# A change to a kernel

A Trainium2 kernel in Tile for eight cores. Each change is traced through the code before it is run; then its result is given, and at the end why.

## The inputs

From the reference program:

~~~python
kernel_name = 'mk_sandwich_d1_jaxref_r8_02f88b'
~~~

The reference program's inputs, by name, type and shape, before any split over the cores:

~~~text
L0_attn_x: bfloat16 [8, 512, 128]
L0_attn_W_in: bfloat16 [128, 128]
L0_attn_W_router: bfloat16 [4, 128]
L0_attn_W_kv: bfloat16 [256, 128]
L0_attn_W_beta: bfloat16 [128, 128]
L0_attn_b_beta: bfloat16 [4, 32]
L0_attn_W_q: bfloat16 [32, 128]
L0_attn_W_out: bfloat16 [128, 32]
L0_ffn_w1_w: bfloat16 [512, 128]
L0_ffn_w1_s: bfloat16 [512]
L0_ffn_w2_w: bfloat16 [512, 128]
L0_ffn_w2_s: bfloat16 [512]
L0_ffn_h1_w: bfloat16 [512, 512]
L0_ffn_h1_s: bfloat16 [512]
L0_ffn_h2_w: bfloat16 [512, 512]
L0_ffn_h2_s: bfloat16 [512]
L0_ffn_w3_w: bfloat16 [128, 512]
L0_ffn_w3_s: bfloat16 [128]
~~~

## The kernel

This version passes the check below.

~~~python
import numpy as np
import concourse.bass as bass
from concourse import mybir
from contextlib import ExitStack
dt = mybir.dt
A = mybir.AluOpType
F = mybir.ActivationFunctionType
AX = mybir.AxisListType.X
T = 512
NB = 4
NS = 32
WS = [112, 112, 112, 112, 64]
WO = [0, 112, 224, 336, 448]
NW = len(WS)
WM = max(WS)
G = 4
PC = 28
f32, f16, bf16 = dt.float32, dt.float16, dt.bfloat16
def input_shard_spec():
    return {"L0_attn_x": (("core_a", "core_b", "hbm"), None, None)}
def _const(nc, pool, name, arr):
    arr = np.ascontiguousarray(arr, dtype=np.float32)
    src = nc.inline_tensor(arr)
    t = pool.tile(list(arr.shape), f32, name=name)
    nc.gpsimd.dma_start(t[:], src[:])
    return t
def kernel(tc, ins, outs):
    nc = tc.nc
    x_in = ins["L0_attn_x"]
    g = lambda k: ins[k][:]
    V, S, PE, GP, SP = nc.vector, nc.scalar, nc.tensor, nc.gpsimd, nc.sync
    with ExitStack() as es:
        cst = es.enter_context(tc.sbuf_pool(name="cst", bufs=1))
        big = es.enter_context(tc.sbuf_pool(name="big", bufs=1))
        dram = es.enter_context(tc.tile_pool(name="dram", bufs=1, space=bass.MemoryType.DRAM))
        sps = es.enter_context(tc.psum_pool(name="sps", bufs=1))
        mps = es.enter_context(tc.psum_pool(name="mps", bufs=3))
        hps = es.enter_context(tc.psum_pool(name="hps", bufs=1))
        qps = es.enter_context(tc.psum_pool(name="qps", bufs=1))
        rps = [sps.tile([128, 512], f32, name=f"ps{k}")[:, 0:NS] for k in range(2)]
        def bank(dtype=f32):
            return mps.tile([128, 2048 // (4 if dtype == f32 else 2)], dtype, name="bank")
        p128 = np.arange(128)
        cc0 = 128
        misc = np.zeros((128, 128 + 112 + 116 + 1 + 16), np.float32)
        misc[:, 0:128] = np.eye(128)
        misc[:112, 128:240] = np.arange(112)[:, None] <= np.arange(112)[None, :]
        misc[:, 240:356] = np.arange(116)[None, :] + 1
        misc[:, 356] = p128
        misc[:, 357:373] = (np.arange(4)[None, :] < np.arange(4)[:, None]).reshape(1, 16)
        miscf = _const(nc, cst, "miscf", misc)
        ident = miscf[:, 0:128]
        iotap = miscf[:, 356:357]
        trimask = miscf[:, 357:373]
        m16 = cst.tile([128, 356], f16, name="m16")
        V.tensor_copy(m16[:], miscf[:, 0:356])
        ident16 = m16[:, 0:128]
        tri16 = m16[:, 128:240]
        iota1 = m16[:, 240:356]
        identb = cst.tile([128, 128], bf16, name="identb")
        V.tensor_copy(identb[:], ident)
        Mt = [big.tile([128, WM // 2, 2, 128], f16, name=f"M{h}") for h in range(2)]
        hist = big.tile([128, WM + 1, NS], f16, name="hist")
        histT = big.tile([128, 128, NS], f16, name="histT")
        Slast = big.tile([128, NS], f16, name="Slast")
        xres = big.tile([WM, NW, 128], bf16, name="xres")
        woT = big.tile([128, 128], f32, name="woT")
        w1s = big.tile([128, 1, 512], f16, name="w1s")
        w2s = big.tile([128, 1, 512], f16, name="w2s")
        h1s = big.tile([128, 4, 512], f16, name="h1s")
        h2s = big.tile([128, 4, 512], f16, name="h2s")
        w3s = big.tile([128, 4, 128], f16, name="w3s")
        wkvT = big.tile([128, NB, 64], bf16, name="wkvT")
        wbT = big.tile([128, 128], bf16, name="wbT")
        bb = big.tile([128, 128], bf16, name="bb")
        qtok = big.tile([WM, NW, NS], f32, name="qtok")
        smh = big.tile([WM, NW, NB], f32, name="smh")
        act = big.tile([WM, NW, NB], f16, name="act")
        uw16 = big.tile([WM, NW, NB], f16, name="uw16")
        xtok = big.tile([WM, NW, 128], f16, name="xtok")
        mine = big.tile([WM, NW, 128], bf16, name="mine")
        halfm = big.tile([128, 4], f32, name="halfm")
        neghalf = big.tile([128, 4], f32, name="neghalf")
        V.memset(halfm[:], 0.5)
        V.memset(neghalf[:], -0.5)
        scrA = [dram.tile([NB, W, 2, NS], f16, name=f"scrA{w}") for w, W in enumerate(WS)]
        scrB = [dram.tile([NB, W, 2, NS], f16, name=f"scrB{w}") for w, W in enumerate(WS)]
        hd = [dram.tile([128, 128, NS], f16, name=f"hd{k}") for k in range(2)]
        def rsqrt(pool, var, P, n, nm, eps=1e-5):
            v = pool.tile([128, n], f32, name=nm + "v")
            r = pool.tile([128, n], f32, name=nm + "r")
            V.tensor_scalar(v[0:P], var, eps, None, op0=A.add)
            GP.tensor_tensor(r[0:P], v[0:P], neghalf[0:P, 0:n], op=A.pow)
            return r
        with tc.sbuf_pool(name="pro", bufs=1) as pro:
            xs = pro.tile([128, 4, 128], bf16, name="xs")
            SP.dma_start(out=xs[:], in_=x_in[0].rearrange("(c p) d -> p c d", p=128))
            wnat = pro.tile([128, 5, 128], bf16, name="wnat")
            S.dma_start(out=wnat[:, 0], in_=g("L0_attn_W_in")[:, :])
            S.dma_start(out=wnat[:, 1:3], in_=g("L0_attn_W_kv").rearrange("(a p) d -> p a d", p=128))
            S.dma_start(out=wnat[:, 3], in_=g("L0_attn_W_beta")[:, :])
            SP.dma_start(out=wnat[0:32, 4], in_=g("L0_attn_W_q")[:, :])
            SP.dma_start(out=wnat[32:36, 4], in_=g("L0_attn_W_router")[:, :])
            wout = pro.tile([128, 32], bf16, name="wout")
            SP.dma_start(out=wout[:], in_=g("L0_attn_W_out")[:, :])
            S.dma_start(out=bb[:], in_=g("L0_attn_b_beta").rearrange("n i -> (n i)").partition_broadcast(128))
            st = pro.tile([128, 4, 6], f32, name="st")
            mv = pro.tile([128, 4, 2], f32, name="mv")
            for c in range(4):
                V.bn_stats(st[:, c], xs[:, c])
                V.bn_aggr(mv[:, c], st[:, c])
            rstd = rsqrt(pro, mv[:, :, 1], 128, 4, "rx")
            xh = pro.tile([128, 4, 128], f32, name="xh")
            pxt = bank()
            for c in range(4):
                V.tensor_scalar(xh[:, c], xs[:, c], mv[:, c, 0:1], rstd[:, c : c + 1], op0=A.subtract, op1=A.mult)
                PE.transpose(pxt[:, c * 128 : (c + 1) * 128], xh[:, c], ident)
            xhT = pro.tile([128, 512], f32, name="xhT")
            S.copy(xhT[:], pxt[:])
            winT = pro.tile([128, 128], f32, name="winT")
            wrq = pro.tile([128, 36], f32, name="wrq")
            pwt = bank(bf16)
            for a in range(4):
                PE.transpose(pwt[:, a * 128 : (a + 1) * 128], wnat[:, a], identb[:])
            PE.transpose(pwt[:, 512:548], wnat[0:36, 4], identb[0:36, 0:36])
            V.tensor_copy(winT[:], pwt[:, 0:128])
            V.tensor_scalar(wrq[:], pwt[:, 512:548], 0.5, None, op0=A.mult)
            V.tensor_scalar(
                wkvT[:].rearrange("p n k -> p (n k)"), pwt[:, 128:384], 0.5, None, op0=A.mult
            )
            V.tensor_scalar(wbT[:], pwt[:, 384:512], 0.5, None, op0=A.mult)
            wo4 = pro.tile([128, 4, 32], bf16, name="wo4")
            V.tensor_copy(wo4[:], wout[:].unsqueeze(1).to_broadcast([128, 4, 32]))
            pwo = bank(bf16)
            PE.transpose(pwo[:, 0:128], wo4[:].rearrange("p a b -> p (a b)"), identb[:])
            V.tensor_copy(woT[:], pwo[:, 0:128])
            pxp = bank()
            PE.matmul(pxp[:], winT[:], xhT[:], start=True, stop=True)
            th0 = pro.tile([128, 512], f32, name="th0")
            S.activation(th0[:], pxp[:], F.Tanh, scale=0.5)
            xp = pro.tile([128, 560], f32, name="xp")
            V.memset(xp[:, 512:560], 0.0)
            V.scalar_tensor_tensor(xp[:, 0:512], th0[:], 1.0, pxp[:], op0=A.add, op1=A.mult)
            plq = bank()
            for w in range(NW):
                PE.matmul(
                    plq[0:WM, w * 36 : w * 36 + 36], xp[:, WO[w] : WO[w] + WM], wrq[:], start=True, stop=True
                )
            lq = plq[0:WM, 0 : NW * 36].rearrange("p (w c) -> p w c", c=36)
            lg = pro.tile([WM, NW, 4], f32, name="lg")
            V.tensor_copy(lg[:], lq[:, :, 32:36])
            S.copy(qtok[:], lq[:, :, 0:32])
            for w in range(NW):
                pxk = bank()
                PE.transpose(pxk[0:WM, 0:128], xp[:, WO[w] : WO[w] + WM], ident)
                S.copy(xtok[:, w], pxk[0:WM, 0:128])
            B4 = [WM, NW, 4]
            mx = pro.tile([WM, NW], f32, name="mx")
            V.tensor_reduce(mx[:], lg[:], axis=AX, op=A.max)
            sm = pro.tile(B4, f32, name="sm")
            V.tensor_tensor(sm[:], lg[:], mx[:].unsqueeze(2).to_broadcast(B4), op=A.subtract)
            S.activation(sm[:], sm[:], F.Exp)
            sms = pro.tile([WM, NW], f32, name="sms")
            V.tensor_reduce(sms[:], sm[:], axis=AX, op=A.add)
            V.reciprocal(sms[:], sms[:])
            V.tensor_tensor(sm[:], sm[:], sms[:].unsqueeze(2).to_broadcast(B4), op=A.mult)
            V.tensor_scalar(smh[:], sm[:], 0.5, None, op0=A.mult)
            lgm = lg[:].unsqueeze(2).to_broadcast([WM, NW, 4, 4])
            lgn = lg[:].unsqueeze(3).to_broadcast([WM, NW, 4, 4])
            cmp = pro.tile([WM, NW, 4, 4], f32, name="cmp")
            eq = pro.tile([WM, NW, 4, 4], f32, name="eq")
            V.tensor_tensor(cmp[:], lgm, lgn, op=A.is_gt)
            V.tensor_tensor(eq[:], lgm, lgn, op=A.is_equal)
            eqf = eq[:].rearrange("p c n m -> p c (n m)")
            V.tensor_tensor(eqf, eqf, trimask[0:WM].unsqueeze(1).to_broadcast([WM, NW, 16]), op=A.mult)
            V.tensor_tensor(cmp[:], cmp[:], eq[:], op=A.add)
            rk = pro.tile(B4, f32, name="rk")
            V.tensor_reduce(rk[:], cmp[:], axis=AX, op=A.add)
            V.tensor_scalar(act[:], rk[:], 1.5, None, op0=A.is_lt)
            uw = pro.tile(B4, f32, name="uw")
            V.tensor_tensor(uw[:], sm[:], act[:], op=A.mult)
            V.tensor_reduce(sms[:], uw[:], axis=AX, op=A.add)
            V.tensor_scalar(sms[:], sms[:], 1e-8, None, op0=A.add)
            V.reciprocal(sms[:], sms[:])
            V.tensor_tensor(uw16[:], uw[:], sms[:].unsqueeze(2).to_broadcast(B4), op=A.mult)
        wk = es.enter_context(tc.sbuf_pool(name="wk", bufs=2))
        wk1 = es.enter_context(tc.sbuf_pool(name="wk1", bufs=1))
        rot = {
            nm: [wk1.tile([128, NS], f16, name=f"{nm}{k}") for k in range(4)] for nm in ("U", "dZ", "th", "ct")
        }
        pst = es.enter_context(tc.sbuf_pool(name="pst", bufs=1))
        V.memset(Slast[:], 0.0)
        for h in range(2):
            GP.memset(Mt[h][:], 0.0)
        win = {}
        def prep(w):
            W = WS[w]
            d = {}
            win[w] = d
            yield
            pc = bank()
            PE.matmul(pc[0:W, 0:4], tri16[0:W, 0:W], act[0:W, w], start=True, stop=True)
            pcb = bank()
            for n in range(4):
                PE.matmul(
                    pcb[:, n * W : (n + 1) * W],
                    act[0:W, w, n : n + 1].to_broadcast([W, 128]),
                    tri16[0:W, 0:W],
                    start=True,
                    stop=True,
                )
            yield
            posA = wk.tile([WM, 4], f32, name="posA")
            V.tensor_tensor(posA[0:W], pc[0:W, 0:4], act[0:W, w], op=A.mult)
            pcv = pcb[:, 0 : 4 * W].rearrange("p (n t) -> p n t", n=4)
            cm = wk.tile([1, 1], f32, name="cm")
            ci = wk.tile([1, 1], dt.int32, name="ci")
            V.tensor_reduce(cm[:], pcv[0:1, :, W - 1], axis=AX, op=A.max)
            yield
            d["ci"] = ci
            oh = wk.tile([128, 4, WM], f16, name="oh", bufs=3)
            d["oh"] = oh
            Gm = wk.tile([WM, 4, 116], f16, name="Gm")
            V.tensor_copy(ci[:], cm[:])
            V.tensor_scalar(Gm[0:W, 0, :], iota1[0:W], posA[0:W, 0:1], None, op0=A.is_equal)
            yield
            for n in range(1, 4):
                V.tensor_scalar(Gm[0:W, n, :], iota1[0:W], posA[0:W, n : n + 1], None, op0=A.is_equal)
                yield
            px = bank()
            for n in range(4):
                PE.matmul(px[:, n * 116 : n * 116 + 116], xtok[0:W, w], Gm[0:W, n], start=True, stop=True)
            V.tensor_scalar(oh[:, 0, 0:W], pcv[:, 0], iotap, None, op0=A.is_equal)
            yield
            xc = wk.tile([128, 4, 116], f16, name="xc")
            S.copy(xc[:].rearrange("p n t -> p (n t)")[:, 0:232], px[:, 0:232])
            V.tensor_scalar(oh[:, 1, 0:W], pcv[:, 1], iotap, None, op0=A.is_equal)
            pw = bank()
            for n in range(4):
                PE.matmul(pw[0:W, n : n + 1], Gm[0:W, n, 0:W], uw16[0:W, w, n : n + 1], start=True, stop=True)
            yield
            S.copy(xc[:].rearrange("p n t -> p (n t)")[:, 232:464], px[:, 232:464])
            V.tensor_scalar(oh[:, 2, 0:W], pcv[:, 2], iotap, None, op0=A.is_equal)
            yield
            V.tensor_scalar(oh[:, 3, 0:W], pcv[:, 3], iotap, None, op0=A.is_equal)
            pk = bank()
            for n in range(4):
                PE.matmul(pk[0:W, n * 64 : n * 64 + 64], xc[:, n, 0:W], wkvT[:, n], start=True, stop=True)
            yield
            kv = pk[0:W, 0:256].rearrange("p (n k j) -> p n k j", n=4, k=2)
            ksq = wk.tile([WM, 4, 32], f32, name="ksq")
            S.activation(ksq[0:W], kv[:, :, 0], F.Square)
            wc = wk.tile([WM, 4], f32, name="wc")
            V.tensor_copy(wc[0:W], pw[0:W, 0:4])
            pb = bank()
            for z in range(2):
                for n in range(4):
                    PE.matmul(
                        pb[0:W, z * 128 + n * 32 : z * 128 + n * 32 + 32],
                        xc[:, n, z : z + W],
                        wbT[:, n * 32 : n * 32 + 32],
                        start=True,
                        stop=True,
                    )
            yield
            wb = wk.tile([WM, 4, 32], f32, name="wb")
            GP.tensor_copy(wb[0:W], wc[0:W].unsqueeze(2).to_broadcast([W, 4, 32]))
            ss = wk.tile([WM, 4], f32, name="ss")
            V.tensor_reduce(ss[0:W], ksq[0:W], axis=AX, op=A.add)
            nrm = wk.tile([WM, 4], f32, name="nrm")
            GP.tensor_tensor(nrm[0:W], ss[0:W], halfm[0:W], op=A.pow)
            tA = wk.tile([WM, 4, 2, 32], f16, name="tA")
            tB = wk.tile([WM, 4, 2, 32], f16, name="tB")
            S.mul(tB[0:W, :, 0], kv[:, :, 1], -1.0)
            yield
            zb = wk.tile([WM, 2, 128], f32, name="zb")
            for z in range(2):
                V.tensor_tensor(zb[0:W, z], pb[0:W, z * 128 : z * 128 + 128], bb[0:W], op=A.add)
                yield
            S.activation(zb[0:W], zb[0:W], F.Tanh, scale=0.5)
            V.tensor_scalar(nrm[0:W], nrm[0:W], 1e-6, None, op0=A.add)
            yield
            b4 = lambda z: zb[0:W, z].rearrange("p (n i) -> p n i", n=4)
            GP.tensor_scalar(tA[0:W, :, 1], b4(0), 0.5, 0.5, op0=A.mult, op1=A.add)
            GP.tensor_scalar(b4(1), b4(1), 0.5, 0.5, op0=A.mult, op1=A.add)
            GP.tensor_tensor(tA[0:W, :, 0], b4(1), wb[0:W], op=A.mult)
            SP.dma_start(
                out=scrA[w][:].rearrange("n p q i -> p n (q i)"), in_=tA[0:W].rearrange("p n q i -> p n (q i)")
            )
            V.reciprocal(nrm[0:W], nrm[0:W])
            yield
            kn = wk.tile([WM, 4, 32], f16, name="kn")
            V.tensor_tensor(kn[0:W], kv[:, :, 0], nrm[0:W].unsqueeze(2).to_broadcast([W, 4, 32]), op=A.mult)
            yield
            S.copy(tB[0:W, :, 1], kn[0:W])
            SP.dma_start(
                out=scrB[w][:].rearrange("n p q i -> p n (q i)"), in_=tB[0:W].rearrange("p n q i -> p n (q i)")
            )
            ptk = bank(f16)
            PE.transpose(ptk[:, 0:W], kn[0:W].rearrange("p n i -> p (n i)"), ident16[0:W, 0:W])
            ptw = bank()
            PE.transpose(ptw[:, 0:W], wb[0:W].rearrange("p n i -> p (n i)"), ident[0:W, 0:W])
            yield
            kncol = wk.tile([128, WM], f16, name="kncol")
            wkcol = wk.tile([128, WM], f16, name="wkcol")
            okcol = wk.tile([128, WM], f16, name="okcol")
            wcol = wk.tile([128, WM], f32, name="wcol")
            omw = wk.tile([128, WM], f32, name="omw")
            S.mul(kncol[:, 0:W], ptk[:, 0:W], -1.0)
            yield
            S.copy(wcol[:, 0:W], ptw[:, 0:W])
            yield
            GP.memset(wkcol[:, 0:1], 0.0)
            GP.tensor_tensor(wkcol[:, 1:W], kncol[:, 1:W], wcol[:, 0 : W - 1], op=A.mult)
            GP.tensor_tensor(okcol[:, 0:W], kncol[:, 0:W], wkcol[:, 0:W], op=A.subtract)
            GP.tensor_scalar(omw[:, 0:W], wcol[:, 0:W], -1.0, 1.0, op0=A.mult, op1=A.add)
            d.update(kncol=kncol, wkcol=wkcol, okcol=okcol, wcol=wcol, omw=omw)
            d["bcb"] = wk.tile([128, WM, 2, NS], f16, name="bcb")
            d["KV"] = wk.tile([128, WM, NS], f16, name="KV")
            d["mc"] = {}
            yield
        def fetch(w, a, b):
            d = win[w]
            L = b - a
            stg = wk.tile([128, PC, 2, NS], f16, name="stg")
            d["stg", a] = stg
            for dst, src in ((stg[:, 0:L], scrB[w]), (d["bcb"][:, a:b], scrA[w])):
                for n in range(4):
                    SP.dma_start(
                        out=dst[32 * n : 32 * n + 32].rearrange("p t q i -> p (t q i)"),
                        in_=src[n, a:b].rearrange("t q i -> (t q i)").partition_broadcast(32),
                    )
        def build(w, a, b):
            d = win[w]
            L = b - a
            stg = d["stg", a]
            mc = wk.tile([128, PC, 2, NS], f16, name="mc")
            d["mc"][a] = mc
            cb = lambda c: c[:, a:b].unsqueeze(2).to_broadcast([128, L, NS])
            GP.tensor_tensor(mc[:, 0:L, 0], stg[:, 0:L, 1], cb(d["okcol"]), op=A.mult)
            GP.tensor_tensor(mc[:, 0:L, 1], stg[:, 0:L, 1], cb(d["wkcol"]), op=A.mult)
            GP.tensor_tensor(d["KV"][:, a:b], stg[:, 0:L, 0], cb(d["kncol"]), op=A.mult)
        def spread(w, a, b):
            H = WS[w] // 2
            h = 0 if a < H else 1
            mc = win[w]["mc"][a]
            for n in range(4):
                sl = slice(32 * n, 32 * n + 32)
                SP.dma_start(out=Mt[h][sl, a - h * H : b - h * H, :, sl], in_=mc[sl, 0 : b - a])
        def pieces(w, half):
            W = WS[w]
            lo, hi = (0, W // 2) if half == 0 else (W // 2, W)
            return [(a, min(a + PC, hi)) for a in range(lo, hi, PC)]
        sv = {}
        def step(w, s, last):
            d = win[w]
            W = WS[w]
            H = W // 2
            M = Mt[0][:, s] if s < H else Mt[1][:, s - H]
            bcb = d["bcb"]
            prev = sv["S1"]
            pt = rps[s % 2]
            U, dZ, th, ct = (rot[nm][s % 4][:] for nm in ("U", "dZ", "th", "ct"))
            PE.matmul(pt, ident16, d["KV"][:, s], start=True, stop=False)
            if s == 0:
                dZ0 = rot["dZ"][3][:]
                V.tensor_tensor(dZ0, prev, bcb[:, 0, 1], op=A.mult)
                PE.matmul(pt, M[:, 0], prev, start=False, stop=False)
                PE.matmul(pt, ident16, dZ0, start=False, stop=True)
            else:
                PE.matmul(pt, M[:, 0], sv["S2"], start=False, stop=False)
                PE.matmul(pt, ident16, sv["dZ"], start=False, stop=False)
                PE.matmul(pt, M[:, 1], sv["th"], start=False, stop=False)
                PE.matmul(pt, ident16, sv["ct"], start=False, stop=True)
            if s < W - 1:
                V.scalar_tensor_tensor(
                    dZ, prev, d["omw"][:, s : s + 1], bcb[:, s + 1, 1], op0=A.mult, op1=A.mult
                )
            S.activation(th, pt, F.Tanh)
            S.activation(U, prev, F.Copy, scale=d["omw"][:, s : s + 1])
            if s < W - 1:
                V.tensor_tensor(ct, th, bcb[:, s, 0], op=A.mult)
            if s == 0:
                GP.tensor_copy(hist[:, 0], prev)
            dst = Slast[:] if last else hist[:, s + 1]
            V.scalar_tensor_tensor(dst, th, d["wcol"][:, s : s + 1], U, op0=A.mult, op1=A.add)
            if last:
                GP.tensor_copy(hist[:, s + 1], Slast[:])
            sv.update(S2=prev, S1=dst, th=th, dZ=dZ, ct=ct)
        def flush(w, a, b):
            SP.dma_start(out=hd[w % 2][a:b].rearrange("q p i -> p q i"), in_=hist[:, a:b])
        def layernorm(src, dst, P, nm):
            st_ = wk.tile([128, 6], f32, name="lnst")
            mv_ = wk.tile([128, 2], f32, name="lnmv")
            V.bn_stats(st_[0:P], src)
            yield
            V.bn_aggr(mv_[0:P], st_[0:P])
            yield
            r_ = rsqrt(wk, mv_[0:P, 1:2], P, 1, "ln")
            yield
            yield
            V.tensor_scalar(dst, src, mv_[0:P, 0:1], r_[0:P], op0=A.subtract, op1=A.mult)
        def hload(w):
            SP.dma_start(out=histT[0 : WS[w] + 1], in_=hd[w % 2][0 : WS[w] + 1])
        def post(w):
            W = WS[w]
            oh = win[w]["oh"]
            prod = pst.tile([WM, NS, NB, NS], f16, name="prod")
            hf = histT[0 : W + 1].rearrange("p (n j) i -> p n j i", n=4)
            sq = qps.tile([128, 128], f32, name="sq")
            def gather(j0):
                ph = hps.tile([128, 4, NB, NS], f32, name="ph", bufs=2)
                for n in range(4):
                    PE.matmul(
                        ph[0:W, :, n], oh[0 : W + 1, n, 0:W], hf[:, n, j0 : j0 + 4], start=True, stop=True
                    )
                return ph
            ph = gather(0)
            yield
            for j0 in range(0, 32, 4):
                nx = gather(j0 + 4) if j0 < 28 else None
                for j in range(j0, j0 + 4, 2):
                    V.tensor_scalar(
                        prod[0:W, j], ph[0:W, j - j0], qtok[0:W, w, j : j + 1], None, op0=A.mult
                    )
                    S.activation(
                        prod[0:W, j + 1], ph[0:W, j + 1 - j0], F.Copy, scale=qtok[0:W, w, j + 1 : j + 2]
                    )
                    yield
                    for q in (j, j + 1):
                        PE.matmul(
                            sq[0:W],
                            ident16[0:W, 0:W],
                            prod[0:W, q].rearrange("p n i -> p (n i)"),
                            start=(q == 0),
                            stop=(q == 31),
                        )
                ph = nx
            yield
            sg = wk.tile([WM, 128], f32, name="sg")
            s2 = wk.tile([WM, 128], f32, name="s2")
            S.activation(sg[0:W], sq[0:W], F.Tanh, scale=0.5)
            S.activation(s2[0:W], sq[0:W], F.Square)
            yield
            s2v = s2[0:W].rearrange("p (n i) -> p n i", n=4)
            GP.tensor_tensor(s2v, s2v, smh[0:W, w].unsqueeze(2).to_broadcast([W, 4, 32]), op=A.mult)
            yield
            V.scalar_tensor_tensor(sg[0:W], sg[0:W], 1.0, s2[0:W], op0=A.add, op1=A.mult)
            yield
            po = bank()
            PE.transpose(po[:, 0:W], sg[0:W], ident[0:W, 0:W])
            yield
            oT = wk.tile([128, WM], f32, name="oT")
            S.copy(oT[:, 0:W], po[:, 0:W])
            yield
            py = bank()
            PE.matmul(py[0:W, 0:128], oT[:, 0:W], woT[:], start=True, stop=True)
            yield
            x1 = wk.tile([WM, 128], f32, name="x1")
            yield from layernorm(py[0:W, 0:128], x1[0:W], W, "a")
            yield
            V.tensor_tensor(x1[0:W], x1[0:W], xres[0:W, w], op=A.add)
            yield
            xh2 = wk.tile([WM, 128], f16, name="xh2")
            yield from layernorm(x1[0:W], xh2[0:W], W, "b")
            yield
            pz = bank(f16)
            PE.transpose(pz[:, 0:W], xh2[0:W], ident16[0:W, 0:W])
            yield
            z = wk.tile([128, WM], f16, name="z")
            S.copy(z[:, 0:W], pz[:, 0:W])
            yield
            p1, p2 = bank(), bank()
            for wt, pp in ((w1s, p1), (w2s, p2)):
                for m in range(4):
                    PE.matmul(
                        pp[:, m * W : (m + 1) * W], wt[:, 0, m * 128 : (m + 1) * 128], z[:, 0:W], start=True, stop=True
                    )
                yield
            sl_ = wk.tile([128, 4 * WM], f32, name="sl_")
            ha = wk.tile([128, 4 * WM], f16, name="ha")
            for m in range(0, 4, 2):
                r = slice(m * W, (m + 2) * W)
                S.activation(sl_[:, r], p1[:, r], F.Tanh, scale=0.5)
                yield
            for m in range(0, 4, 2):
                r = slice(m * W, (m + 2) * W)
                V.scalar_tensor_tensor(sl_[:, r], sl_[:, r], 1.0, p1[:, r], op0=A.add, op1=A.mult)
                yield
            for m in range(0, 4, 2):
                r = slice(m * W, (m + 2) * W)
                V.tensor_tensor(ha[:, r], sl_[:, r], p2[:, r], op=A.mult)
                yield
            for wt in (h1s, h2s):
                hb = wk.tile([128, 4 * WM], f16, name="hb")
                pp = bank()
                for m in range(4):
                    for kk in range(4):
                        PE.matmul(
                            pp[:, m * W : (m + 1) * W],
                            wt[:, kk, m * 128 : (m + 1) * 128],
                            ha[:, kk * W : (kk + 1) * W],
                            start=(kk == 0),
                            stop=(kk == 3),
                        )
                    yield
                    if m % 2:
                        r = slice((m - 1) * W, (m + 1) * W)
                        S.activation(hb[:, r], pp[:, r], F.Gelu)
                yield
                ha = hb
            pf = bank()
            for kk in range(4):
                PE.matmul(
                    pf[0:W, 0:128], ha[:, kk * W : (kk + 1) * W], w3s[:, kk], start=(kk == 0), stop=(kk == 3)
                )
            yield
            o1 = wk.tile([WM, 128], f32, name="o1")
            yield from layernorm(pf[0:W, 0:128], o1[0:W], W, "c")
            yield
            GP.tensor_tensor(mine[0:W, w], o1[0:W], x1[0:W], op=A.add)
        def ffn_weights():
            with tc.sbuf_pool(name="fw", bufs=1) as fw:
                for nm, kk, k in (("w1", 1, 512), ("w2", 1, 512), ("h1", 4, 512), ("h2", 4, 512), ("w3", 4, 128)):
                    t_ = fw.tile([128, 4, 512], bf16, name="raw", bufs=2)[:, 0:kk, 0:k]
                    SP.dma_start_transpose(out=t_, in_=g(f"L0_ffn_{nm}_w")[:, :])
                    s_ = fw.tile([128, 512], bf16, name="s_", bufs=2)[:, 0:k]
                    SP.dma_start(out=s_, in_=g(f"L0_ffn_{nm}_s").partition_broadcast(128))
                    o_ = dict(w1=w1s, w2=w2s, h1=h1s, h2=h2s, w3=w3s)[nm]
                    if o_ is w2s:
                        GP.tensor_scalar(s_, s_, 0.5, None, op0=A.mult)
                    for q in range(kk):
                        GP.tensor_tensor(o_[:, q], t_[:, q], s_, op=A.mult)
        for w in range(NW):
            SP.dma_start(out=xres[0 : WS[w], w], in_=x_in[0, WO[w] : WO[w] + WS[w]])
        V.memset(mine[:].rearrange("p w d -> p (w d)"), 0.0)
        V.memset(histT[:].rearrange("p q i -> p (q i)"), 0.0)
        def list_steps(gen, n, chunks):
            total = chunks
            done = 0
            k = 0
            for k in range(1, n + 1):
                while done < total * k / n:
                    if next(gen, "end") == "end":
                        break
                    done += 1
                yield
            for _ in gen:
                pass
        def run(*gens):
            for g_ in gens:
                for _ in g_:
                    pass
        def fill(w):
            for p in pieces(w, 1):
                fetch(w, *p)
            if w > 0:
                hload(w - 1)
            yield
            if w + 1 < NW:
                yield from prep(w + 1)
            for p in pieces(w, 1):
                build(w, *p)
                spread(w, *p)
                yield
            if w + 1 < NW:
                for p in pieces(w + 1, 0):
                    fetch(w + 1, *p)
                    build(w + 1, *p)
                    yield
            if w > 0:
                for _ in range(6 if w + 1 == NW else 0):
                    yield
                yield from post(w - 1)
        run(prep(0))
        for p in ((0, 8), (8, 28), (28, 56)):
            fetch(0, *p)
            build(0, *p)
            spread(0, *p)
        for k in range(2):
            SP.dma_start(out=hd[k][:], in_=histT[:])
        ET = mybir.EngineType
        ms = es.enter_context(ExitStack())
        ffn_weights()
        ms.enter_context(tc.manual_schedule(engines={ET.PE, ET.Activation, ET.DVE, ET.SP, ET.Pool}))
        sv.update(S1=Slast[:])
        for w in range(NW):
            W = WS[w]
            H = W // 2
            fl = list_steps(fill(w), H - 2, 34 if w == 0 else 110 if w + 1 < NW else 80)
            for s in range(H):
                if s == H - 1:
                    run(fl)
                step(w, s, s == H - 1)
                if s % 8 == 7:
                    flush(w, s - 7, s + 1)
                next(fl, None)
                if s == H - 6:
                    cnt = nc.values_load(win[w]["ci"][0:1, 0:1], min_val=0, max_val=W)
            if w + 1 < NW:
                for p in pieces(w + 1, 0):
                    spread(w + 1, *p)
            lo = H - H % 8
            flush(w, lo, H + 1)
            with ExitStack() as nest:
                for s0 in range(H, W, G):
                    nest.enter_context(tc.If(cnt > s0))
                    for s in range(s0, s0 + G):
                        step(w, s, s == s0 + G - 1)
                    flush(w, s0 + 1, s0 + G + 1)
            sv.update(S1=Slast[:], S2=None)
        ms.close()
        hload(NW - 1)
        run(post(NW - 1))
        every = pst.tile([WM, 8, NW, 128], bf16, name="every")
        with tc.collective(replica_groups=[list(range(8))], shared_outs=[every[:]], sems=1) as cc:
            (recv,) = cc.sems
            cc.remote_dma_broadcast_einops(
                every[:].rearrange("p r w d -> p r (w d)"),
                mine[:].rearrange("p w d -> p (w d)"),
                remote_sem=recv,
                repeat="R p f -> S p R f",
            )
            cc.wait_inc(recv, 16, acquire=[every[:]])
        for w in range(NW):
            (SP if w % 2 else S).dma_start(
                out=outs[0][:, WO[w] : WO[w] + WS[w]].rearrange("b p d -> p b d"), in_=every[0 : WS[w], :, w]
            )
~~~

## The check

Each version is built for the chip and then run in the instruction-level simulator with its race detector on. The run must end, and the outputs must be finite and agree with the reference within bounds. A version can fail by a data race, a semaphore race, a deadlock, NaN or inf, wrong values, a read of memory that it has not written, or a refusal by the build. The simulator fills memory that was never written with NaN and refuses most reads of bytes that still belong to an earlier tile. Tile gives a tile its slot at its first write; tiles of one tag take their slots in the order in which the code first writes them, while other ready work may be reordered; a deadlock over slots is found when the kernel is built. The race detector takes semaphore waits and drains, with what follows from them, as order. Queue order serves between TensorE's matmuls and transposes, except in the row-tile case below; on another engine it does not order a compute instruction's write after an earlier compute instruction's read, whatever the distance. It also counts as data races, when nothing orders them, two engines on one PSUM bank and 32-partition quadrant, reads included; two matmuls from different row tiles of one tiling mode into one bank and quadrant; and two Pool instructions in which different Q7 cores both read or both write the same 16 partitions, the cores being counted from each operand's start partition. A wait on an engine's compute instruction covers its earlier compute instructions. Most reads of SBUF or PSUM bytes last written under another tensor's name are refused, padding included.

## Change 1, to the kernel above

~~~diff
--- before.py
+++ after.py
@@ -9,12 +9,12 @@
 T = 512
 NB = 4
 NS = 32
-WS = [112, 112, 112, 112, 64]
-WO = [0, 112, 224, 336, 448]
+WS = [104, 104, 104, 104, 96]
+WO = [0, 104, 208, 312, 416]
 NW = len(WS)
 WM = max(WS)
 G = 4
-PC = 28
+PC = 26
 f32, f16, bf16 = dt.float32, dt.float16, dt.bfloat16
 def input_shard_spec():
     return {"L0_attn_x": (("core_a", "core_b", "hbm"), None, None)}
@@ -34,12 +34,13 @@
         big = es.enter_context(tc.sbuf_pool(name="big", bufs=1))
         dram = es.enter_context(tc.tile_pool(name="dram", bufs=1, space=bass.MemoryType.DRAM))
         sps = es.enter_context(tc.psum_pool(name="sps", bufs=1))
-        mps = es.enter_context(tc.psum_pool(name="mps", bufs=3))
+        mps = es.enter_context(tc.psum_pool(name="mps", bufs=2))
         hps = es.enter_context(tc.psum_pool(name="hps", bufs=1))
-        qps = es.enter_context(tc.psum_pool(name="qps", bufs=1))
         rps = [sps.tile([128, 512], f32, name=f"ps{k}")[:, 0:NS] for k in range(2)]
-        def bank(dtype=f32):
-            return mps.tile([128, 2048 // (4 if dtype == f32 else 2)], dtype, name="bank")
+        def bank(dtype=f32, name="bank"):
+            return mps.tile([128, 2048 // (4 if dtype == f32 else 2)], dtype, name=name)
+        def pbank(dtype=f32):
+            return bank(dtype, "pbank")
         p128 = np.arange(128)
         cc0 = 128
         misc = np.zeros((128, 128 + 112 + 116 + 1 + 16), np.float32)
@@ -190,6 +191,7 @@
         }
         pst = es.enter_context(tc.sbuf_pool(name="pst", bufs=1))
         V.memset(Slast[:], 0.0)
+        GP.memset(hist[:], 0.0)
         for h in range(2):
             GP.memset(Mt[h][:], 0.0)
         win = {}
@@ -198,9 +200,9 @@
             d = {}
             win[w] = d
             yield
-            pc = bank()
+            pcb = pbank()
+            pc = pcb[:, 448:452]
             PE.matmul(pc[0:W, 0:4], tri16[0:W, 0:W], act[0:W, w], start=True, stop=True)
-            pcb = bank()
             for n in range(4):
                 PE.matmul(
                     pcb[:, n * W : (n + 1) * W],
@@ -227,7 +229,7 @@
             for n in range(1, 4):
                 V.tensor_scalar(Gm[0:W, n, :], iota1[0:W], posA[0:W, n : n + 1], None, op0=A.is_equal)
                 yield
-            px = bank()
+            px = pbank()
             for n in range(4):
                 PE.matmul(px[:, n * 116 : n * 116 + 116], xtok[0:W, w], Gm[0:W, n], start=True, stop=True)
             V.tensor_scalar(oh[:, 0, 0:W], pcv[:, 0], iotap, None, op0=A.is_equal)
@@ -235,7 +237,7 @@
             xc = wk.tile([128, 4, 116], f16, name="xc")
             S.copy(xc[:].rearrange("p n t -> p (n t)")[:, 0:232], px[:, 0:232])
             V.tensor_scalar(oh[:, 1, 0:W], pcv[:, 1], iotap, None, op0=A.is_equal)
-            pw = bank()
+            pw = px[:, 464:468]
             for n in range(4):
                 PE.matmul(pw[0:W, n : n + 1], Gm[0:W, n, 0:W], uw16[0:W, w, n : n + 1], start=True, stop=True)
             yield
@@ -243,16 +245,13 @@
             V.tensor_scalar(oh[:, 2, 0:W], pcv[:, 2], iotap, None, op0=A.is_equal)
             yield
             V.tensor_scalar(oh[:, 3, 0:W], pcv[:, 3], iotap, None, op0=A.is_equal)
-            pk = bank()
+            pk = pbank()
             for n in range(4):
                 PE.matmul(pk[0:W, n * 64 : n * 64 + 64], xc[:, n, 0:W], wkvT[:, n], start=True, stop=True)
             yield
-            kv = pk[0:W, 0:256].rearrange("p (n k j) -> p n k j", n=4, k=2)
-            ksq = wk.tile([WM, 4, 32], f32, name="ksq")
-            S.activation(ksq[0:W], kv[:, :, 0], F.Square)
             wc = wk.tile([WM, 4], f32, name="wc")
             V.tensor_copy(wc[0:W], pw[0:W, 0:4])
-            pb = bank()
+            pb = pk[:, 256:512]
             for z in range(2):
                 for n in range(4):
                     PE.matmul(
@@ -263,6 +262,10 @@
                         stop=True,
                     )
             yield
+            kv = pk[0:W, 0:256].rearrange("p (n k j) -> p n k j", n=4, k=2)
+            ksq = wk.tile([WM, 4, 32], f32, name="ksq")
+            S.activation(ksq[0:W], kv[:, :, 0], F.Square)
+            yield
             wb = wk.tile([WM, 4, 32], f32, name="wb")
             GP.tensor_copy(wb[0:W], wc[0:W].unsqueeze(2).to_broadcast([W, 4, 32]))
             ss = wk.tile([WM, 4], f32, name="ss")
@@ -296,9 +299,9 @@
             SP.dma_start(
                 out=scrB[w][:].rearrange("n p q i -> p n (q i)"), in_=tB[0:W].rearrange("p n q i -> p n (q i)")
             )
-            ptk = bank(f16)
+            ptk = pbank(f16)
             PE.transpose(ptk[:, 0:W], kn[0:W].rearrange("p n i -> p (n i)"), ident16[0:W, 0:W])
-            ptw = bank()
+            ptw = pbank()
             PE.transpose(ptw[:, 0:W], wb[0:W].rearrange("p n i -> p (n i)"), ident[0:W, 0:W])
             yield
             kncol = wk.tile([128, WM], f16, name="kncol")
@@ -318,6 +321,7 @@
             d["bcb"] = wk.tile([128, WM, 2, NS], f16, name="bcb")
             d["KV"] = wk.tile([128, WM, NS], f16, name="KV")
             d["mc"] = {}
+            d["ready"] = True
             yield
         def fetch(w, a, b):
             d = win[w]
@@ -337,9 +341,15 @@
             mc = wk.tile([128, PC, 2, NS], f16, name="mc")
             d["mc"][a] = mc
             cb = lambda c: c[:, a:b].unsqueeze(2).to_broadcast([128, L, NS])
+            GP.tensor_tensor(d["KV"][:, a:b], stg[:, 0:L, 0], cb(d["kncol"]), op=A.mult)
+            yield from idle(3)
+            GP.tensor_tensor(mc[:, 0:L, 1], stg[:, 0:L, 1], cb(d["wkcol"]), op=A.mult)
+            yield from idle(3)
             GP.tensor_tensor(mc[:, 0:L, 0], stg[:, 0:L, 1], cb(d["okcol"]), op=A.mult)
-            GP.tensor_tensor(mc[:, 0:L, 1], stg[:, 0:L, 1], cb(d["wkcol"]), op=A.mult)
-            GP.tensor_tensor(d["KV"][:, a:b], stg[:, 0:L, 0], cb(d["kncol"]), op=A.mult)
+            yield from idle(3)
+        def idle(n):
+            for _ in range(n):
+                yield
         def spread(w, a, b):
             H = WS[w] // 2
             h = 0 if a < H else 1
@@ -381,11 +391,11 @@
             if s < W - 1:
                 V.tensor_tensor(ct, th, bcb[:, s, 0], op=A.mult)
             if s == 0:
-                GP.tensor_copy(hist[:, 0], prev)
-            dst = Slast[:] if last else hist[:, s + 1]
+                S.copy(hist[:, 0], prev)
+            dst = hist[:, s + 1]
             V.scalar_tensor_tensor(dst, th, d["wcol"][:, s : s + 1], U, op0=A.mult, op1=A.add)
             if last:
-                GP.tensor_copy(hist[:, s + 1], Slast[:])
+                V.scalar_tensor_tensor(Slast[:], th, d["wcol"][:, s : s + 1], U, op0=A.mult, op1=A.add)
             sv.update(S2=prev, S1=dst, th=th, dZ=dZ, ct=ct)
         def flush(w, a, b):
             SP.dma_start(out=hd[w % 2][a:b].rearrange("q p i -> p q i"), in_=hist[:, a:b])
@@ -405,9 +415,9 @@
         def post(w):
             W = WS[w]
             oh = win[w]["oh"]
-            prod = pst.tile([WM, NS, NB, NS], f16, name="prod")
+            prod = [pst.tile([WM, NS // 2, NB, NS], f16, name=f"prod{k}") for k in range(2)]
             hf = histT[0 : W + 1].rearrange("p (n j) i -> p n j i", n=4)
-            sq = qps.tile([128, 128], f32, name="sq")
+            sq = bank()[:, 0:128]
             def gather(j0):
                 ph = hps.tile([128, 4, NB, NS], f32, name="ph", bufs=2)
                 for n in range(4):
@@ -415,41 +425,47 @@
                         ph[0:W, :, n], oh[0 : W + 1, n, 0:W], hf[:, n, j0 : j0 + 4], start=True, stop=True
                     )
                 return ph
-            ph = gather(0)
-            yield
-            for j0 in range(0, 32, 4):
-                nx = gather(j0 + 4) if j0 < 28 else None
-                for j in range(j0, j0 + 4, 2):
-                    V.tensor_scalar(
-                        prod[0:W, j], ph[0:W, j - j0], qtok[0:W, w, j : j + 1], None, op0=A.mult
-                    )
-                    S.activation(
-                        prod[0:W, j + 1], ph[0:W, j + 1 - j0], F.Copy, scale=qtok[0:W, w, j + 1 : j + 2]
-                    )
+            def accum(q):
+                PE.matmul(
+                    sq[0:W],
+                    ident16[0:W, 0:W],
+                    prod[(q % 8) // 4][0:W, q // 8 * 4 + q % 4].rearrange("p n i -> p (n i)"),
+                    start=(q == 0),
+                    stop=(q == 31),
+                )
+            for j0 in range(0, 32, 8):
+                pa = gather(j0)
+                yield
+                pb = gather(j0 + 4)
+                for q in range(5):
+                    if q < 4:
+                        j = j0 + q
+                        V.tensor_scalar(
+                            prod[0][0:W, j0 // 2 + q], pa[0:W, q], qtok[0:W, w, j : j + 1], None, op0=A.mult
+                        )
                     yield
-                    for q in (j, j + 1):
-                        PE.matmul(
-                            sq[0:W],
-                            ident16[0:W, 0:W],
-                            prod[0:W, q].rearrange("p n i -> p (n i)"),
-                            start=(q == 0),
-                            stop=(q == 31),
+                    if q < 4:
+                        accum(j0 + q)
+                    if q > 0:
+                        accum(j0 + 3 + q)
+                    if q < 4:
+                        j = j0 + 4 + q
+                        S.activation(
+                            prod[1][0:W, j0 // 2 + q], pb[0:W, q], F.Copy, scale=qtok[0:W, w, j : j + 1]
                         )
-                ph = nx
             yield
             sg = wk.tile([WM, 128], f32, name="sg")
             s2 = wk.tile([WM, 128], f32, name="s2")
-            S.activation(sg[0:W], sq[0:W], F.Tanh, scale=0.5)
             S.activation(s2[0:W], sq[0:W], F.Square)
-            yield
             s2v = s2[0:W].rearrange("p (n i) -> p n i", n=4)
             GP.tensor_tensor(s2v, s2v, smh[0:W, w].unsqueeze(2).to_broadcast([W, 4, 32]), op=A.mult)
             yield
+            S.activation(sg[0:W], sq[0:W], F.Tanh, scale=0.5)
+            yield from idle(2)
             V.scalar_tensor_tensor(sg[0:W], sg[0:W], 1.0, s2[0:W], op0=A.add, op1=A.mult)
             yield
             po = bank()
             PE.transpose(po[:, 0:W], sg[0:W], ident[0:W, 0:W])
-            yield
             oT = wk.tile([128, WM], f32, name="oT")
             S.copy(oT[:, 0:W], po[:, 0:W])
             yield
@@ -458,39 +474,35 @@
             yield
             x1 = wk.tile([WM, 128], f32, name="x1")
             yield from layernorm(py[0:W, 0:128], x1[0:W], W, "a")
-            yield
-            V.tensor_tensor(x1[0:W], x1[0:W], xres[0:W, w], op=A.add)
-            yield
+            GP.tensor_tensor(x1[0:W], x1[0:W], xres[0:W, w], op=A.add)
+            yield from idle(2)
             xh2 = wk.tile([WM, 128], f16, name="xh2")
             yield from layernorm(x1[0:W], xh2[0:W], W, "b")
             yield
             pz = bank(f16)
             PE.transpose(pz[:, 0:W], xh2[0:W], ident16[0:W, 0:W])
-            yield
             z = wk.tile([128, WM], f16, name="z")
             S.copy(z[:, 0:W], pz[:, 0:W])
             yield
             p1, p2 = bank(), bank()
+            sl_ = wk.tile([128, 4 * WM], f32, name="sl_")
+            ha = wk.tile([128, 4 * WM], f16, name="ha")
+            rr = [slice(m * W, (m + 2) * W) for m in (0, 2)]
             for wt, pp in ((w1s, p1), (w2s, p2)):
                 for m in range(4):
                     PE.matmul(
                         pp[:, m * W : (m + 1) * W], wt[:, 0, m * 128 : (m + 1) * 128], z[:, 0:W], start=True, stop=True
                     )
                 yield
-            sl_ = wk.tile([128, 4 * WM], f32, name="sl_")
-            ha = wk.tile([128, 4 * WM], f16, name="ha")
-            for m in range(0, 4, 2):
-                r = slice(m * W, (m + 2) * W)
-                S.activation(sl_[:, r], p1[:, r], F.Tanh, scale=0.5)
-                yield
-            for m in range(0, 4, 2):
-                r = slice(m * W, (m + 2) * W)
-                V.scalar_tensor_tensor(sl_[:, r], sl_[:, r], 1.0, p1[:, r], op0=A.add, op1=A.mult)
-                yield
-            for m in range(0, 4, 2):
-                r = slice(m * W, (m + 2) * W)
-                V.tensor_tensor(ha[:, r], sl_[:, r], p2[:, r], op=A.mult)
-                yield
+                S.activation(sl_[:, rr[wt is w2s]], p1[:, rr[wt is w2s]], F.Tanh, scale=0.5)
+            V.scalar_tensor_tensor(sl_[:, rr[0]], sl_[:, rr[0]], 1.0, p1[:, rr[0]], op0=A.add, op1=A.mult)
+            yield
+            V.scalar_tensor_tensor(sl_[:, rr[1]], sl_[:, rr[1]], 1.0, p1[:, rr[1]], op0=A.add, op1=A.mult)
+            yield
+            V.tensor_tensor(ha[:, rr[0]], sl_[:, rr[0]], p2[:, rr[0]], op=A.mult)
+            yield
+            V.tensor_tensor(ha[:, rr[1]], sl_[:, rr[1]], p2[:, rr[1]], op=A.mult)
+            yield
             for wt in (h1s, h2s):
                 hb = wk.tile([128, 4 * WM], f16, name="hb")
                 pp = bank()
@@ -505,10 +517,9 @@
                         )
                     yield
                     if m % 2:
-                        r = slice((m - 1) * W, (m + 1) * W)
-                        S.activation(hb[:, r], pp[:, r], F.Gelu)
-                yield
+                        S.activation(hb[:, rr[m // 2]], pp[:, rr[m // 2]], F.Gelu)
                 ha = hb
+            yield
             pf = bank()
             for kk in range(4):
                 PE.matmul(
@@ -517,7 +528,6 @@
             yield
             o1 = wk.tile([WM, 128], f32, name="o1")
             yield from layernorm(pf[0:W, 0:128], o1[0:W], W, "c")
-            yield
             GP.tensor_tensor(mine[0:W, w], o1[0:W], x1[0:W], op=A.add)
         def ffn_weights():
             with tc.sbuf_pool(name="fw", bufs=1) as fw:
@@ -535,47 +545,36 @@
             SP.dma_start(out=xres[0 : WS[w], w], in_=x_in[0, WO[w] : WO[w] + WS[w]])
         V.memset(mine[:].rearrange("p w d -> p (w d)"), 0.0)
         V.memset(histT[:].rearrange("p q i -> p (q i)"), 0.0)
-        def list_steps(gen, n, chunks):
-            total = chunks
-            done = 0
-            k = 0
-            for k in range(1, n + 1):
-                while done < total * k / n:
-                    if next(gen, "end") == "end":
-                        break
-                    done += 1
-                yield
-            for _ in gen:
-                pass
         def run(*gens):
             for g_ in gens:
                 for _ in g_:
                     pass
-        def fill(w):
+        def load2(w):
             for p in pieces(w, 1):
                 fetch(w, *p)
-            if w > 0:
-                hload(w - 1)
-            yield
-            if w + 1 < NW:
-                yield from prep(w + 1)
+            yield from idle(5)
             for p in pieces(w, 1):
-                build(w, *p)
+                yield from build(w, *p)
                 spread(w, *p)
+        def load1(w):
+            for p in pieces(w, 0):
+                fetch(w, *p)
+            yield from idle(5)
+            for p in pieces(w, 0):
+                yield from build(w, *p)
+        def loads(w):
+            yield from load2(w)
+            while w + 1 < NW and not win.get(w + 1, {}).get("ready"):
                 yield
             if w + 1 < NW:
-                for p in pieces(w + 1, 0):
-                    fetch(w + 1, *p)
-                    build(w + 1, *p)
-                    yield
-            if w > 0:
-                for _ in range(6 if w + 1 == NW else 0):
-                    yield
-                yield from post(w - 1)
+                yield from load1(w + 1)
+        def delayed(n, gen):
+            yield from idle(n)
+            yield from gen
         run(prep(0))
-        for p in ((0, 8), (8, 28), (28, 56)):
+        for p in ((0, 8), (8, 30), (30, 52)):
             fetch(0, *p)
-            build(0, *p)
+            run(build(0, *p))
             spread(0, *p)
         for k in range(2):
             SP.dma_start(out=hd[k][:], in_=histT[:])
@@ -584,17 +583,24 @@
         ffn_weights()
         ms.enter_context(tc.manual_schedule(engines={ET.PE, ET.Activation, ET.DVE, ET.SP, ET.Pool}))
         sv.update(S1=Slast[:])
+        gens = []
         for w in range(NW):
             W = WS[w]
             H = W // 2
-            fl = list_steps(fill(w), H - 2, 34 if w == 0 else 110 if w + 1 < NW else 80)
+            must = [loads(w)]
+            if w + 1 < NW:
+                must.append(prep(w + 1))
+            gens += must
+            if w > 0:
+                gens.append(delayed(13, post(w - 1)))
             for s in range(H):
                 if s == H - 1:
-                    run(fl)
+                    for g_ in must:
+                        run(g_)
                 step(w, s, s == H - 1)
                 if s % 8 == 7:
                     flush(w, s - 7, s + 1)
-                next(fl, None)
+                gens = [g_ for g_ in gens if next(g_, 0) is None]
                 if s == H - 6:
                     cnt = nc.values_load(win[w]["ci"][0:1, 0:1], min_val=0, max_val=W)
             if w + 1 < NW:
@@ -607,10 +613,11 @@
                     nest.enter_context(tc.If(cnt > s0))
                     for s in range(s0, s0 + G):
                         step(w, s, s == s0 + G - 1)
-                    flush(w, s0 + 1, s0 + G + 1)
             sv.update(S1=Slast[:], S2=None)
+            flush(w, H + 1, W + 1)
+            hload(w)
         ms.close()
-        hload(NW - 1)
+        run(*gens)
         run(post(NW - 1))
         every = pst.tile([WM, 8, NW, 128], bf16, name="every")
         with tc.collective(replica_groups=[list(range(8))], shared_outs=[every[:]], sems=1) as cc:
~~~

### Trace

1. Hunks in order.
 - `WS`, `WO` and `PC` become 104/104/104/104/96, offsets 0..416, and 26.
 - `mps` drops to bufs=2, `qps` goes, and a `pbank` tag is added.
 - `GP.memset(hist[:])` is new.
 - `prep`: `pc` lives in `pcb`, `pw` in `px`, `pb` in `pk`, and `ksq` moves later.
 - `build` becomes a generator and reorders its writes.
 - `step`: `hist[:,0]` is copied by S; the last state goes to `hist` and to `Slast`.
 - `post`: `prod` is split in two, `sq` comes from `bank`, and the gather and FFN pacing is new.
 - `fill` is replaced by `loads`, `prep` and a delayed `post`. `flush(w, H + 1, W + 1)` and `hload(w)` now follow the Ifs.

2. Sizes. 4*104+96 = 512 and 416 + 96 = 512. For the last window `xp[:, 416:520]` reaches past 512, and `V.memset(xp[:, 512:560], 0.0)` writes those columns. H is 52 or 48; `range(52, 104, 4)` gives 13 groups ending at 104, and `range(48, 96, 4)` gives 12. `hist` has 105 rows and the last write is `hist[:, 104]`. Pieces are (0,26),(26,52),(52,78),(78,104), and for 96 (0,26),(26,48),(48,74),(74,96). The first pieces, 8, 22 and 22 long, fit 26. `Mt` holds 52 steps. All indices fit.

3. PSUM space. `sps` 2, `bank` 2, `pbank` 2, and `ph` 4*4*32*4 = 2048 B times 2 bufs = 2. The total is 8 banks of 8.

4. Do shared columns collide? `pcb` uses 0..415 and `pc` 448..451. `px` uses 0..463 and `pw` 464..467. `pk` uses 0..255 and `pb` 256..511. Each matmul there is a complete `start=True, stop=True` group. The Trainium skill (PSUM) says `first_mm` clears bits, not data, and nothing accumulates afterwards, so earlier results survive.

5. Do two engines meet on one of these banks? `S.copy` of `px` stands beside the `pw` matmuls and V's `wc` read; `tB` on S stands beside `zb` on V over `pk`. Both views belong to one tile, and Tile serialises cross-engine pairs on one bank within a tensor, manual order included. Closed.

6. Do the two `pbank` slots suffice? The order is pcb(A), px(B), pk(A), ptk(B), ptw(A). The last `pcb` read, `oh[:, 3]`, stands before the first `pk` matmul. The last `px` read is `wc`, before `ptk`. The last `pk` read is `kn`, before `ptw`. The next `pcb` takes B after `kncol` has read `ptk`. In the prologue, pxt, pwt, pwo, pxp, plq and pxk each find the tile two places back already fully read in program order.

7. Does `loads` spin for ever? `run(loads(w))` comes before `run(prep(w+1))`, and the loop waits on "ready". Yields in `prep`: 7 through `Gm`, 8 to 10 for `oh`, 11 `pk`, 12 `pb`, 13 `ksq`, 14 `tB`, 16 `zb`, 17, 18, 19 `kn`, 20, 21, 22, then `ready` at 23. Every trip s advances both generators, so it is set by s=22, well before s=51. `load2` takes 5 + 2*9 = 23 yields, and `load1` another 23, so about 47 in all. It ends before s=51 on its own.

8. Do step operands exist? At s=51 `dZ` reads `bcb[:, 52, 1]`, fetched by `load2` at s=0. `KV[:, 52:]` and `Mt[1]` are written by s=23. `Mt[0]` for w+1 is spread after the s loop, when only `Mt[1]` is still used. `mc` and `stg` have two slots each, and each pair is consumed before the next pair's first write: `mc` of `load1` is spread at window end, before the next `load2`.

9. `post` length. The gather loop yields 4*6 = 24, then 1, 1, 2, 1, 1, 1 bring 31; layernorm a 35, idle 37, layernorm b 41, then 42, 43, p1/p2 45, V stages 49, FFN 57, 58, 59, and layernorm c 63. With the delay of 13 this exceeds 52 trips, so 39 nexts of the post run in its own window and the rest spill over. Is there a slot deadlock in `bank` with the next post?

10. Slots within one post: sq A, po B, py A, pz B, p1 A, p2 B, h1's pp A, h2's pp B. In the next window the old post reaches yield 53 at s=13 and issues h1's last Gelu at s=14. The new post first writes `sq` at its third next, s=15, taking A, which is free. h2's pp holds B until its Gelu; `pf` then takes B and is read until s=24. The new `po` is first written past yield 28 of its post, after s=40. No program-order cycle appears. `prod0` and `prod1` of the old post were consumed long before s=14; `x1` has two slots.

11. Gather arithmetic. At j0=8, V writes `prod[0][4+q]`, and `accum(8+q)` reads `prod[0]` at 1*4+q. S writes `prod[1][4+q]`, and `accum(12+q)` reads the same place one trip later. q=4 ends with `accum(j0+7)`; for j0=24 that is 31, the stop. `accum(0)` is first. `ph` pa and pb are both read before the next pair. All correct.

12. `histT` lifetime. `hload(w)` follows the window's flushes. The next window's `post(w)` gathers from s=13 to about s=32, and the next `hload` comes at that window's end. For the last, `post(3)` has had 35 nexts by then, past its final gather at about next 20. Tile orders the overwrite.

13. Flush coverage. Window 104: flushes up to 48, then (48,53), then (53,105). Are skipped rows written? `GP.memset(hist[:], 0.0)` writes them before any flush. Skipped rows later hold finite older states, and `oh` is zero for rows above the count, so they add nothing.

14. `Slast` state. The final step writes `hist[:, s+1]` and `Slast` from the same `th` and `U`. Inside the next If, S1 is `hist[:, s0]`, the nearest completed state. After the Ifs S1 is `Slast`, written by the last group taken. Two V writes of `Slast` with no reader between, s=51 and s=55, are ordered: PE waits on V's later `ct`, S on PE, and V on S. `S.copy(hist[:, 0], prev)` is SBUF f16, legal.

15. Other moved work. `x1` add on GP touches only SBUF and starts at partition 0, so each core keeps its own partitions. `rr[wt is w2s]` gives halves 0 then 1 of `p1`, both filled before the first Tanh. The filter keeps generators that yield None. `run(*gens)` finishes `post(3)` before `post(4)`, and the collective reads a complete `mine`.

16. No fault was followed to a failure. The riskiest new access is the overlapped posts' `sq` in a two-slot tag; the Gelu at s=14, before `accum(0)` at s=15, closes it. The flush of rows from skipped Ifs is closed by the memset. The forecast is a pass, with residual risk in semaphores around the nested Ifs.

Verdict before the run: it passes the check (chance of passing: 80 in 100).

### Result

The version passed the check.

## Why change 1 passed

A near version read memory that it had not written, or went out of bounds:

~~~text
concourse.bass_interp.WorkerFailure: Worker process crashed during simulation: 1 (exit code 1), 2 (exit code 1), 3 (exit code 1), 4 (exit code 1), 5 (exit code 1), 6 (exit code 1), 7 (exit code 1), 8 (exit code 1)
Worker 1 raised RuntimeError: Attempt to read data for sbuf tensor hist_122 (id: 11) accessed memory that's partially uninitialized
(The other workers' errors are in this exception's `raised`, and on stderr.)
~~~

From that version to this one:

~~~diff
--- before.py
+++ after.py
@@ -192,4 +192,5 @@
         pst = es.enter_context(tc.sbuf_pool(name="pst", bufs=1))
         V.memset(Slast[:], 0.0)
+        GP.memset(hist[:], 0.0)
         for h in range(2):
             GP.memset(Mt[h][:], 0.0)
~~~

The riskiest part of this change is the history flush. The old `flush(w, s0 + 1, s0 + G + 1)` stood inside each `tc.If(cnt > s0)`, so it read only rows that the same arm had just written. The rows of skipped arms came from DRAM, where `hd` had been filled from the zeroed `histT`.

Now one `flush(w, H + 1, W + 1)` follows all the arms. In window 0 it reads `hist` rows 53 to 104, whichever arms ran. A skipped arm writes none of its four rows. The only line that gives those bytes a value under the name `hist` is `GP.memset(hist[:], 0.0)`.

The near version lacks exactly that line and stops with "sbuf tensor hist_122 ... partially uninitialized". The message names no instruction. By elimination the reader is the unconditional flush: the flushes of rows 0 to 52 read only rows that `step` has written, row 0 by its `S.copy(hist[:, 0], prev)`, and `prev` inside `step` is always a state that an earlier executed step, or the memset of `Slast`, has written.

The deciding rule is the check's: a DMA's read of SBUF bytes never written is refused. Values stay right because `oh` compares the running count with the partition index, so rows above the count select nothing, and a finite row times zero adds nothing. In later windows the skipped rows hold zeros or older finite states.

On a chip. No chip run of this version is shown, and a pass in the simulator leaves that open.

The trace in hindsight. The forecast was right. Step 13 decided it: it asked "Are skipped rows written?" and closed it with the memset, which is what the near run shows. Step 16 ranked the two-slot `bank` tag first and the flush second; the near run bears out only the flush. The pass settles the doubts over `bank` and `pbank` slots and, for the simulator only, those over the shared PSUM banks and the residual risk around the nested Ifs. Step 5 rested on Tile's handling of one bank within a tensor under manual scheduling, which the printed kernel does not itself show.

To carry over. When a copy-out is moved from inside conditional arms to after them, list the rows that skipped arms leave unwritten. Find the line that writes those rows first, and check that their consumer gives them zero weight with finite contents.
